# Gathers split into two parts per slot, z cut into high and low parts per tile, hot lookups respaced, MLP layers shifted by one piece

A Trainium2 kernel in raw Bass, reviewed for correctness before it was run.

## The reference

~~~python
import numpy as np
import jax
import jax.numpy as jnp
def _softmax(x, axis=-1):
    return jax.nn.softmax(x, axis=axis)
def _gelu(x):
    return jax.nn.gelu(x, approximate=True)
def _silu(x):
    return jax.nn.silu(x)
def _sigmoid(x):
    return jax.nn.sigmoid(x)
def _layernorm(x, axis=-1, eps=1e-05):
    m = jnp.mean(x, axis=axis, keepdims=True)
    v = jnp.var(x, axis=axis, keepdims=True)
    return (x - m) / jnp.sqrt(v + eps)
def _scatter_add(tgt, idx, src, axis=0):
    return tgt.at[idx].add(src)
def _segment_sum(src, seg, n):
    return jax.ops.segment_sum(src, seg, n)
kernel_name = 'mk_dlrm_tower_d1_rec_r8_764e8f'
def setup_inputs(seed: int=0):
    np.random.seed(seed)
    _w = jnp.asarray
    def _rec_inputs():
        import jax
        import jax.numpy as jnp
        _tk = jax.random.key(seed)
        ids = jnp.stack([jax.random.randint(jax.random.fold_in(_tk, 200 + f), (2048,), 0, v, jnp.int32) for f, v in enumerate([12500, 12500, 1000, 1000, 12500, 125000, 1000, 12500, 1000, 1000, 12500, 12500, 1000, 12500, 1250, 1000, 12500, 1250, 12500, 1000, 1250, 1250, 1000, 1000, 1000, 1000])], axis=1)
        tbl_0 = 0.05 * jax.random.normal(jax.random.fold_in(_tk, 500 + 0), (12500, 128), jnp.float32)
        tbl_1 = 0.05 * jax.random.normal(jax.random.fold_in(_tk, 500 + 1), (12500, 128), jnp.float32)
        tbl_2 = 0.05 * jax.random.normal(jax.random.fold_in(_tk, 500 + 2), (1000, 128), jnp.float32)
        tbl_3 = 0.05 * jax.random.normal(jax.random.fold_in(_tk, 500 + 3), (1000, 128), jnp.float32)
        tbl_4 = 0.05 * jax.random.normal(jax.random.fold_in(_tk, 500 + 4), (12500, 128), jnp.float32)
        tbl_5 = 0.05 * jax.random.normal(jax.random.fold_in(_tk, 500 + 5), (125000, 128), jnp.float32)
        tbl_6 = 0.05 * jax.random.normal(jax.random.fold_in(_tk, 500 + 6), (1000, 128), jnp.float32)
        tbl_7 = 0.05 * jax.random.normal(jax.random.fold_in(_tk, 500 + 7), (12500, 128), jnp.float32)
        tbl_8 = 0.05 * jax.random.normal(jax.random.fold_in(_tk, 500 + 8), (1000, 128), jnp.float32)
        tbl_9 = 0.05 * jax.random.normal(jax.random.fold_in(_tk, 500 + 9), (1000, 128), jnp.float32)
        tbl_10 = 0.05 * jax.random.normal(jax.random.fold_in(_tk, 500 + 10), (12500, 128), jnp.float32)
        tbl_11 = 0.05 * jax.random.normal(jax.random.fold_in(_tk, 500 + 11), (12500, 128), jnp.float32)
        tbl_12 = 0.05 * jax.random.normal(jax.random.fold_in(_tk, 500 + 12), (1000, 128), jnp.float32)
        tbl_13 = 0.05 * jax.random.normal(jax.random.fold_in(_tk, 500 + 13), (12500, 128), jnp.float32)
        tbl_14 = 0.05 * jax.random.normal(jax.random.fold_in(_tk, 500 + 14), (1250, 128), jnp.float32)
        tbl_15 = 0.05 * jax.random.normal(jax.random.fold_in(_tk, 500 + 15), (1000, 128), jnp.float32)
        tbl_16 = 0.05 * jax.random.normal(jax.random.fold_in(_tk, 500 + 16), (12500, 128), jnp.float32)
        tbl_17 = 0.05 * jax.random.normal(jax.random.fold_in(_tk, 500 + 17), (1250, 128), jnp.float32)
        tbl_18 = 0.05 * jax.random.normal(jax.random.fold_in(_tk, 500 + 18), (12500, 128), jnp.float32)
        tbl_19 = 0.05 * jax.random.normal(jax.random.fold_in(_tk, 500 + 19), (1000, 128), jnp.float32)
        tbl_20 = 0.05 * jax.random.normal(jax.random.fold_in(_tk, 500 + 20), (1250, 128), jnp.float32)
        tbl_21 = 0.05 * jax.random.normal(jax.random.fold_in(_tk, 500 + 21), (1250, 128), jnp.float32)
        tbl_22 = 0.05 * jax.random.normal(jax.random.fold_in(_tk, 500 + 22), (1000, 128), jnp.float32)
        tbl_23 = 0.05 * jax.random.normal(jax.random.fold_in(_tk, 500 + 23), (1000, 128), jnp.float32)
        tbl_24 = 0.05 * jax.random.normal(jax.random.fold_in(_tk, 500 + 24), (1000, 128), jnp.float32)
        tbl_25 = 0.05 * jax.random.normal(jax.random.fold_in(_tk, 500 + 25), (1000, 128), jnp.float32)
        _rk = jax.random.fold_in(_tk, 7)
        r_dense_features = -0.000520686 + 1.00062 * jax.random.normal(jax.random.fold_in(_rk, 101), (2048, 128), jnp.float32)
        W_top1 = 0.0405887 * jax.random.normal(jax.random.fold_in(_tk, 801), (607, 512), jnp.float32)
        W_top2 = 0.0441942 * jax.random.normal(jax.random.fold_in(_tk, 802), (512, 256), jnp.float32)
        W_top3 = 0.0625 * jax.random.normal(jax.random.fold_in(_tk, 803), (256, 1), jnp.float32)
        b_top1 = jnp.zeros((512,), jnp.float32)
        b_top2 = jnp.zeros((256,), jnp.float32)
        return (r_dense_features, ids, tbl_0, tbl_1, tbl_2, tbl_3, tbl_4, tbl_5, tbl_6, tbl_7, tbl_8, tbl_9, tbl_10, tbl_11, tbl_12, tbl_13, tbl_14, tbl_15, tbl_16, tbl_17, tbl_18, tbl_19, tbl_20, tbl_21, tbl_22, tbl_23, tbl_24, tbl_25, W_top1, b_top1, W_top2, b_top2, W_top3)
    r_dense_features, ids, tbl_0, tbl_1, tbl_2, tbl_3, tbl_4, tbl_5, tbl_6, tbl_7, tbl_8, tbl_9, tbl_10, tbl_11, tbl_12, tbl_13, tbl_14, tbl_15, tbl_16, tbl_17, tbl_18, tbl_19, tbl_20, tbl_21, tbl_22, tbl_23, tbl_24, tbl_25, W_top1, b_top1, W_top2, b_top2, W_top3 = _rec_inputs()
    def _L0_rec_setup():
        import jax, jax.numpy as jnp
        import numpy as np
        B, F, D = (2048, 26, 128)
        key = jax.random.key(seed)
        k1, k2 = jax.random.split(key)
        dense_features = jax.random.normal(k1, (B, D), dtype=jnp.float32)
        sparse_features = jax.random.normal(k2, (B, F, D), dtype=jnp.float32)
        return {'dense_features': dense_features, 'sparse_features': sparse_features}
    _L0_rec_all = _L0_rec_setup()
    _L0_rec_in = {k: v for k, v in _L0_rec_all.items() if k in ()}
    del _L0_rec_all
    return {'r_dense_features': r_dense_features, 'ids': ids, 'tbl_0': tbl_0, 'tbl_1': tbl_1, 'tbl_2': tbl_2, 'tbl_3': tbl_3, 'tbl_4': tbl_4, 'tbl_5': tbl_5, 'tbl_6': tbl_6, 'tbl_7': tbl_7, 'tbl_8': tbl_8, 'tbl_9': tbl_9, 'tbl_10': tbl_10, 'tbl_11': tbl_11, 'tbl_12': tbl_12, 'tbl_13': tbl_13, 'tbl_14': tbl_14, 'tbl_15': tbl_15, 'tbl_16': tbl_16, 'tbl_17': tbl_17, 'tbl_18': tbl_18, 'tbl_19': tbl_19, 'tbl_20': tbl_20, 'tbl_21': tbl_21, 'tbl_22': tbl_22, 'tbl_23': tbl_23, 'tbl_24': tbl_24, 'tbl_25': tbl_25, 'W_top1': W_top1, 'b_top1': b_top1, 'W_top2': W_top2, 'b_top2': b_top2, 'W_top3': W_top3}
def reference(r_dense_features, ids, tbl_0, tbl_1, tbl_2, tbl_3, tbl_4, tbl_5, tbl_6, tbl_7, tbl_8, tbl_9, tbl_10, tbl_11, tbl_12, tbl_13, tbl_14, tbl_15, tbl_16, tbl_17, tbl_18, tbl_19, tbl_20, tbl_21, tbl_22, tbl_23, tbl_24, tbl_25, W_top1, b_top1, W_top2, b_top2, W_top3):
    import jax
    import jax.numpy as jnp
    def _L0_rec_ref(dense_features, sparse_features):
        import jax, jax.numpy as jnp
        import numpy as np
        B, F, D = (2048, 26, 128)
        combined = jnp.concatenate([dense_features[:, None, :], sparse_features], axis=1)
        interactions = jnp.einsum('bfd,bgd->bfg', combined, combined)
        iu0, iu1 = np.triu_indices(F + 1, k=1)
        interactions_flat = interactions[:, iu0, iu1]
        return jnp.concatenate([dense_features, interactions_flat], axis=1)
    e = jnp.stack([tbl_0[ids[:, 0]], tbl_1[ids[:, 1]], tbl_2[ids[:, 2]], tbl_3[ids[:, 3]], tbl_4[ids[:, 4]], tbl_5[ids[:, 5]], tbl_6[ids[:, 6]], tbl_7[ids[:, 7]], tbl_8[ids[:, 8]], tbl_9[ids[:, 9]], tbl_10[ids[:, 10]], tbl_11[ids[:, 11]], tbl_12[ids[:, 12]], tbl_13[ids[:, 13]], tbl_14[ids[:, 14]], tbl_15[ids[:, 15]], tbl_16[ids[:, 16]], tbl_17[ids[:, 17]], tbl_18[ids[:, 18]], tbl_19[ids[:, 19]], tbl_20[ids[:, 20]], tbl_21[ids[:, 21]], tbl_22[ids[:, 22]], tbl_23[ids[:, 23]], tbl_24[ids[:, 24]], tbl_25[ids[:, 25]]], axis=1)
    z = _L0_rec_ref(r_dense_features, e)
    z = z.reshape(z.shape[0], -1)
    h = jnp.concatenate([z, r_dense_features], axis=1)
    h = jnp.maximum(h @ W_top1 + b_top1, 0.0)
    h = jnp.maximum(h @ W_top2 + b_top2, 0.0)
    y = h @ W_top3
    return y
_drawn_inputs = setup_inputs
def setup_inputs(seed=0):
    import zlib
    import numpy as np
    out = dict(_drawn_inputs(seed))
    spreads = {'b_top1': (0.0, 0.1), 'b_top2': (0.0, 0.1)}
    factors = {}
    for name, (base, spread) in spreads.items():
        noise = np.random.default_rng([zlib.crc32(name.encode()), seed]).standard_normal(out[name].shape)
        drawn = base * np.exp(spread * noise) if base else spread * noise
        out[name] = jnp.asarray(drawn.astype(out[name].dtype))
    for name, factor in factors.items():
        out[name] = (out[name] * factor).astype(out[name].dtype)
    return out
~~~

## The kernel before

This version passed the check below.

~~~python
from contextlib import ExitStack
import concourse.bass as bass
from concourse import mybir
F32 = mybir.dt.float32
F32R = mybir.dt.float32r
F16 = mybir.dt.float16
I32 = mybir.dt.int32
ALU = mybir.AluOpType
ACT = mybir.ActivationFunctionType
P = 128
HOT_TABLE = 1000
HOT_ROWS = 8
MAX_HOT = 6
DVE, SCALAR = 0, 1
def dlrm_tower(nc, dense, ids, tables, w1, b1, w2, b2, w3, y):
    B, D = dense.shape
    NF = len(tables)
    FEATS = NF + 1
    PAIRS = FEATS * NF // 2
    H1, H2 = w2.shape
    TILES = B // P
    UNITS = TILES // 2
    UNIT = 2 * P
    assert D == P and w1.shape[0] == 2 * D + PAIRS and TILES == 2 * UNITS
    HOT = [f for f in range(NF) if tables[f].shape[0] == HOT_TABLE][-MAX_HOT:]
    COLD = [f for f in range(NF) if f not in HOT]
    NH, NC = len(HOT), len(COLD)
    HOT_P = HOT_TABLE // HOT_ROWS
    HOT_RUNS = NH // 2
    STAGES = 5
    assert NH % 2 == 0 and HOT_P <= P
    turned_features = [0] + [f + 1 for f in COLD]
    slot_of = {f: n for n, f in enumerate(turned_features)}
    cold = []
    for f in turned_features:
        if cold and len(cold[-1]) < 4 and cold[-1][-1] == f - 1:
            cold[-1].append(f)
        else:
            cold.append([f])
    COLD_RUNS = [cold, cold[:-1] + [cold[-1][:1], cold[-1][1:]]]
    NCOLD = [len(runs) for runs in COLD_RUNS]
    TURNS = sum(NCOLD)
    assert len(cold[-1]) > 1 and (TURNS + HOT_RUNS) % 2 == 0
    PIECES = 8
    spaced = [[] for _ in range(PIECES)]
    for n in range(NCOLD[0]):
        spaced[n] += [("hot", n // 2)] * (n % 2 == 0 and n // 2 < HOT_RUNS) + [("cold", n)]
    eager = [[("hot", n) for n in range(HOT_RUNS)] + [("cold", 0)]] + [[("cold", n)] for n in range(1, NCOLD[0])]
    eager += [[]] * (PIECES - len(eager))
    second = [[("cold", n)] if n < NCOLD[1] else [] for n in range(PIECES)]
    assert NCOLD[1] <= PIECES
    def engine_of(kind, run):
        return DVE if kind == "cold" and run % 2 == 0 else SCALAR
    def number(first_unit):
        out, made = {}, [0, 0]
        for slot, plan in enumerate([eager if first_unit else spaced, second]):
            for piece in plan:
                for kind, run in piece:
                    who = engine_of(kind, run)
                    out[slot, kind, run] = (len(out) % 2, who, made[who])
                    made[who] += 1
        return out, made
    NUMBERED = {first: number(first)[0] for first in (True, False)}
    COPIES = number(False)[1]
    def is_first(u):
        return isinstance(u, int) and u == 0
    def plan_of(u, slot):
        return second if slot else eager if is_first(u) else spaced
    ROWS = 32
    GROUP = P // ROWS
    IN_BANK = 4
    GRAMS = 4
    COLS = FEATS - 1
    WIDE = GROUP * COLS
    Q = -(-COLS // GROUP)
    K1 = Q + 1
    M1, M2 = H1 // P, H2 // P
    HUSES = M1 + M2
    assert GRAMS * 2 * IN_BANK * GROUP == P and ROWS >= FEATS and IN_BANK * WIDE <= 512
    with ExitStack() as ctx:
        def sb(name, shape, dt=F32):
            return ctx.enter_context(nc.sbuf_tensor(name, shape, dt))
        def ps(name, shape, dt=F32):
            return ctx.enter_context(nc.psum_tensor(name, shape, dt))
        def sem(name):
            return ctx.enter_context(nc.semaphore(name))
        idx = sb("idx", [P, TILES + 2, NF], I32)
        idx_slot = sb("idx_slot", [P, 2, NF], I32)
        emb = sb("emb", [P, 2, NC + 1, D])
        ident = sb("ident", [P, P])
        xT = sb("xT", [P, 2, P, ROWS])
        denseT = sb("denseT", [P, UNIT])
        held = sb("held", [P, NH, P])
        hot = sb("hot", [HOT_P, NH, 2, HOT_ROWS, D], F32R)
        onehot = [sb(f"onehot{i}", [HOT_P, HOT_ROWS, UNIT], F32R) for i in range(2)]
        row_of = sb("row_of", [HOT_P, HOT_ROWS])
        hot_idx = sb("hot_idx", [P, TILES, NH])
        hot_idxT = sb("hot_idxT", [P, B], F16)
        pick = sb("pick", [P, NH, P], F16)
        with nc.sbuf_tensor("stage", [HOT_P, STAGES, HOT_ROWS * D], F32) as stage:
            pass
        z = sb("z", [P, Q, UNIT])
        z_high = sb("z_high", [P, K1, UNIT], F32R)
        z_low = sb("z_low", [P, K1, UNIT], F32R)
        with nc.sbuf_tensor("wz", [P, K1, H1], F32) as wz:
            pass
        wz_low = sb("wz_low", [P, K1, H1], F32R)
        wz_high = sb("wz_high", [P, K1, H1], F32R)
        with nc.sbuf_tensor("w2s", [P, M1, H2], F32) as w2s:
            pass
        w2_low = sb("w2_low", [P, M1, H2], F32R)
        w2_high = sb("w2_high", [P, M1, H2], F32R)
        w3s = sb("w3s", [P, M2])
        b1s = sb("b1s", [P, M1])
        b2s = sb("b2s", [P, M2])
        with nc.sbuf_tensor("wd2", [P, H1], F32) as wd2, nc.sbuf_tensor("ones", [P, P], F32) as ones:
            pass
        h1_high = sb("h1_high", [P, M1, UNIT], F32R)
        h1_low = sb("h1_low", [P, M1, UNIT], F32R)
        h1 = sb("h1", [P, 2, UNIT])
        h2 = sb("h2", [P, M2, UNIT])
        y_sb = sb("y_sb", [P, TILES])
        t_ps = [ps(f"t_ps{i}", [P, 4, P]) for i in range(2)]
        g_ps = [ps(f"g_ps{i}", [P, 2, 512]) for i in range(2)]
        h_ps = ps("h_ps", [P, 512])
        s_ps = ps("s_ps", [P, 2, UNIT])
        idx_landed = sem("idx_landed")
        dense_landed = [sem(f"dense_landed{s}") for s in range(2)]
        gathered = [sem(f"gathered{s}") for s in range(2)]
        table_landed = [sem(f"table_landed{s}") for s in range(STAGES)]
        w_landed = sem("w_landed")
        wd_landed = sem("wd_landed")
        bias_landed = sem("bias_landed")
        ones_set = sem("ones_set")
        ident_ready = sem("ident_ready")
        rows_numbered = sem("rows_numbered")
        idx_pad_zero = sem("idx_pad_zero")
        pads_zero = sem("pads_zero")
        hot_idxT_zero = sem("hot_idxT_zero")
        wz_zero = sem("wz_zero")
        wd_summed = sem("wd_summed")
        weights_high = sem("weights_high")
        weights_cut = sem("weights_cut")
        hot_idx_ready = sem("hot_idx_ready")
        hot_idx_turned = sem("hot_idx_turned")
        hot_idxT_ready = sem("hot_idxT_ready")
        pick_ready = sem("pick_ready")
        table_high = sem("table_high")
        table_cut = sem("table_cut")
        idx_copied = sem("idx_copied")
        slots_begun = sem("slots_begun")
        turned = sem("turned")
        spread = sem("spread")
        onehot_ready = sem("onehot_ready")
        looked_up = sem("looked_up")
        copied = [sem("copied_dve"), sem("copied_act")]
        held_moved = sem("held_moved")
        dense_high = sem("dense_high")
        dense_cut = sem("dense_cut")
        gram_done = sem("gram_done")
        z_dve = sem("z_dve")
        z_act = sem("z_act")
        z_high_cut = sem("z_high_cut")
        z_cut = sem("z_cut")
        h_done = sem("h_done")
        h_ready = sem("h_ready")
        h_low_cut = sem("h_low_cut")
        y_done = sem("y_done")
        y_copied = sem("y_copied")
        y_stored = sem("y_stored")
        block = ctx.enter_context(nc.Block())
        dense_tiles = dense.rearrange("(p t) d -> p t d", t=TILES)
        def weight_rows():
            out, row = [], D
            for f in range(COLS):
                for j in range(GROUP):
                    c0 = f + (j - f) % GROUP
                    n = -(-(COLS - c0) // GROUP)
                    if n > 0:
                        r0 = row + c0 - f
                        part = ROWS * j + f
                        out.append((wz[part:part + 1, c0 // GROUP:c0 // GROUP + n, :],
                                    w1[r0:r0 + GROUP * (n - 1) + 1:GROUP, :].rearrange("(o q) n -> o q n", o=1)))
                row += COLS - f
            return out
        LOADS = weight_rows()
        @block.sync
        def _(sp):
            sp.dma_start(idx[:, 0:TILES, :], ids.rearrange("(p t) f -> p t f", t=TILES)).then_inc(idx_landed, 16)
            def load_dense(t, slot):
                sp.dma_start(emb[:, slot, 0, :], dense_tiles[:, bass.ds(t, 1), :].rearrange("p o d -> p (o d)")
                             ).then_inc(dense_landed[slot], 16)
            def load_weights(n, of):
                for dst, src in LOADS[n::of]:
                    sp.dma_start(dst, src).then_inc(w_landed, 16)
            for h, f in enumerate(HOT):
                if h >= STAGES:
                    sp.wait_ge(table_cut, h - STAGES + 1)
                sp.dma_start(stage[:, h % STAGES, :], tables[f].rearrange("(p k) d -> p (k d)", k=HOT_ROWS)
                             ).then_inc(table_landed[h % STAGES], 16)
                if h == 1:
                    for slot in range(2):
                        load_dense(slot, slot)
            sp.wait_ge(wz_zero, 1)
            load_weights(0, 2)
            for slot in range(2):
                sp.wait_ge(turned, NCOLD[0] + slot * NCOLD[1])
                load_dense(2 + slot, slot)
                load_weights(1 + 2 * slot, 4)
            with sp.Fori(2, UNITS) as u:
                for slot in range(2):
                    sp.wait_ge(turned, TURNS * (u - 1) + NCOLD[0] + slot * NCOLD[1])
                    load_dense(2 * u + slot, slot)
            sp.wait_ge(y_copied, UNITS)
            sp.dma_start(y.rearrange("(p t) o -> p (t o)", t=TILES), y_sb[:]).then_inc(y_stored, 16)
            sp.wait_ge(y_stored, 16)
        @block.gpsimd
        def _(pool):
            pool.memset(ones[:], 1.0).then_inc(ones_set, 1)
            pool.wait_ge(ones_set, 1)
            pool.affine_select(out=ident[:], in_=ones[:], compare_op=ALU.is_equal, fill=0.0, base=0,
                               pattern=[[-1, P]], channel_multiplier=1).then_inc(ident_ready, 1)
            pool.iota(row_of[:], [[1, HOT_ROWS]], base=0, channel_multiplier=HOT_ROWS,
                      allow_small_or_imprecise_dtypes=True).then_inc(rows_numbered, 1)
            with pool.Fori(0, UNITS) as u:
                for slot in range(2):
                    pool.wait_ge(idx_copied, 2 * u + slot + 1)
                    pool.sem_inc(slots_begun, 1)
                    for c, f in enumerate(COLD):
                        pool.indirect_dma_start(
                            emb[:, slot, c + 1, :], None, tables[f][:, :],
                            bass.IndirectOffsetOnAxis(ap=idx_slot[:, slot, f:f + 1], axis=0)
                        ).then_inc(gathered[slot], 16)
        @block.tensor
        def _(pe):
            def spread_indices(u, c):
                if not (is_first(u) and c == 0):
                    pe.wait_ge(onehot_ready, NH * u + 2 * c)
                for n in range(2):
                    last = pe.matmul(s_ps[:, n, :], pick[:, 2 * c + n, :], hot_idxT[:, bass.ds(UNIT * u, UNIT)],
                                     start=True, stop=True)
                last.then_inc(spread, 1)
            def look_up(u, c, bank):
                for n in range(2):
                    h = 2 * c + n
                    if is_first(u):
                        pe.wait_ge(table_cut, h + 1)
                    pe.wait_ge(onehot_ready, NH * u + h + 1)
                    if n == 1 and c + 1 < HOT_RUNS:
                        spread_indices(u, c + 1)
                    out = t_ps[bank][:, 2 * n:2 * n + 2, :].rearrange("d a s -> d (a s)")
                    for part in (1, 0):
                        for k in range(HOT_ROWS):
                            last = pe.matmul(out, hot[:, h, part, k, :], onehot[n][:, k, :],
                                             start=(part == 1 and k == 0), stop=(part == 0 and k == HOT_ROWS - 1))
                    last.then_inc(looked_up, 1)
            def turn(u, slot, run, bank):
                if run == 0:
                    pe.wait_ge(dense_landed[slot], 16 * (u + 1))
                    pe.wait_ge(gathered[slot], 16 * NC * (u + 1))
                for n, f in enumerate(COLD_RUNS[slot][run]):
                    last = pe.transpose(t_ps[bank][:, n, :], emb[:, slot, slot_of[f], :], ident[:])
                last.then_inc(turned, 1)
            def fill(u, slot, kind, run):
                bank, _, _ = NUMBERED[is_first(u)][slot, kind, run]
                before = [k for k in NUMBERED[is_first(u)] if NUMBERED[is_first(u)][k][0] == bank]
                at = before.index((slot, kind, run))
                if at:
                    _, who, n = NUMBERED[is_first(u)][before[at - 1]]
                    pe.wait_ge(copied[who], COPIES[who] * u + n + 1)
                elif not is_first(u):
                    was = is_first(u - 1) if isinstance(u, int) else False
                    last = [k for k in NUMBERED[was] if NUMBERED[was][k][0] == bank][-1]
                    _, who, n = NUMBERED[was][last]
                    pe.wait_ge(copied[who], COPIES[who] * (u - 1) + n + 1)
                if kind == "hot":
                    look_up(u, run, bank)
                else:
                    turn(u, slot, run, bank)
            def gram(u, slot, i):
                m = 2 * GRAMS * u + GRAMS * slot + i // 2
                if i == 0:
                    for who in (DVE, SCALAR):
                        n = 1 + max(v[2] for k, v in NUMBERED[False].items() if k[0] <= slot and v[1] == who)
                        pe.wait_ge(copied[who], COPIES[who] * u + n)
                    if slot:
                        pe.wait_ge(held_moved, u + 1)
                if i % 2 == 0 and not (is_first(u) and slot == 0 and i < 4):
                    pe.wait_ge(z_dve, m - 1)
                    pe.wait_ge(z_act, m - 1)
                x = xT[:, slot]
                for n in range(IN_BANK):
                    s0 = GROUP * (IN_BANK * i + n)
                    last = pe.matmul(g_ps[i // 2 % 2][0:P - ROWS + FEATS, i % 2, n * WIDE:(n + 1) * WIDE],
                                     x[:, s0:s0 + GROUP, :].rearrange("d s f -> d (s f)")[:, 0:P - ROWS + FEATS],
                                     x[:, s0:s0 + GROUP, 1:FEATS], start=True, stop=True)
                if i % 2 == 1:
                    last.then_inc(gram_done, 1)
            def in_parts(out, w_high, w_low, x_high, x_low, start, stop):
                pe.matmul(out, w_low, x_high, start=start, stop=False)
                pe.matmul(out, w_high, x_low, start=False, stop=False)
                return pe.matmul(out, w_high, x_high, start=False, stop=stop)
            def layers(u, i):
                out = h_ps[:, 0:UNIT]
                if i < M1:
                    if i == 0:
                        if is_first(u):
                            pe.wait_ge(weights_cut, 2)
                            pe.wait_ge(bias_landed, 64)
                        else:
                            pe.wait_ge(y_copied, u)
                        pe.wait_ge(z_cut, u + 1)
                        pe.wait_ge(dense_cut, u + 1)
                    else:
                        pe.wait_ge(h_ready, HUSES * u + i)
                    cols = slice(P * i, P * (i + 1))
                    for q in range(K1):
                        last = in_parts(out, wz_high[:, q, cols], wz_low[:, q, cols], z_high[:, q, :],
                                        z_low[:, q, :], q == 0, q == K1 - 1)
                    last.then_inc(h_done, 1)
                elif i < HUSES:
                    cols = slice(P * (i - M1), P * (i - M1 + 1))
                    pe.wait_ge(h_ready, HUSES * u + i)
                    if i == M1:
                        pe.wait_ge(h_low_cut, M1 * (u + 1))
                    for k in range(M1):
                        last = in_parts(out, w2_high[:, k, cols], w2_low[:, k, cols], h1_high[:, k, :],
                                        h1_low[:, k, :], k == 0, k == M1 - 1)
                    last.then_inc(h_done, 1)
                elif i == PIECES - 1:
                    pe.wait_ge(h_ready, HUSES * (u + 1))
                    for tile in range(2):
                        for c in range(M2):
                            last = pe.matmul(h_ps[:, tile:tile + 1], h2[:, c, P * tile:P * (tile + 1)],
                                             w3s[:, c:c + 1], start=(c == 0), stop=(c == M2 - 1))
                    last.then_inc(y_done, 1)
            def step(u, slot, new=True, grams=True, unit=True, ahead=True):
                for i in range(PIECES):
                    if new:
                        for kind, run in plan_of(u, slot)[i]:
                            fill(u, slot, kind, run)
                    if grams:
                        gram(u if slot else u - 1, 1 - slot, i)
                    if new and ahead and slot and i == 4:
                        spread_indices(u + 1, 0)
                    if slot and unit:
                        layers(u - 1, i)
            pe.wait_ge(ident_ready, 1)
            pe.wait_ge(hot_idx_ready, 1)
            for t in range(TILES):
                c = t // 4
                last = pe.transpose(g_ps[c // 2][0:NH, c % 2, P * (t % 4):P * (t % 4 + 1)], hot_idx[:, t, :],
                                    ident[:])
            last.then_inc(hot_idx_turned, 1)
            pe.wait_ge(hot_idxT_ready, 1)
            pe.wait_ge(pick_ready, 1)
            spread_indices(0, 0)
            step(0, 0, grams=False)
            pe.wait_ge(pads_zero, 1)
            step(0, 1, unit=False)
            step(1, 0)
            step(1, 1)
            with pe.Fori(2, UNITS - 1) as u:
                step(u, 0)
                step(u, 1)
            step(UNITS - 1, 0)
            step(UNITS - 1, 1, ahead=False)
            step(UNITS, 0, new=False)
            step(UNITS, 1, new=False, grams=False)
        def copy_bank(engine, copy, u, slot, kind, run):
            bank, who, _ = NUMBERED[is_first(u)][slot, kind, run]
            if kind == "cold":
                engine.wait_ge(turned, TURNS * u + NCOLD[0] * slot + run + 1)
                runs = COLD_RUNS[slot][run]
                if run == 0:
                    if slot == 0 and not is_first(u):
                        engine.wait_ge(dense_cut, u)
                    copy(denseT[:, P * slot:P * (slot + 1)], t_ps[bank][:, 0, :])
                copy(xT[:, slot, :, runs[0]:runs[-1] + 1].rearrange("d s f -> d f s"),
                     t_ps[bank][:, 0:len(runs), :]).then_inc(copied[who], 1)
            else:
                engine.wait_ge(looked_up, NH * u + 2 * run + 2)
                f0, f1 = HOT[2 * run] + 1, HOT[2 * run + 1] + 1
                both = t_ps[bank][:].rearrange("d (h a) s -> d h a s", h=2)
                copy(xT[:, 0, :, f0:f1 + 1:f1 - f0].rearrange("d s f -> d f s"), both[:, :, 0, :])
                copy(held[:, 2 * run:2 * run + 2, :], both[:, :, 1, :]).then_inc(copied[who], 1)
        def copy_pairs(engine, copy, u, slot, m, members, done):
            engine.wait_ge(gram_done, 2 * GRAMS * u + GRAMS * slot + m + 1)
            g = g_ps[m % 2][:, :, 0:IN_BANK * WIDE].rearrange("r e (n s c) -> r e n s c", n=IN_BANK, s=GROUP)
            size = 2 * GROUP * IN_BANK
            s0 = P * slot + size * m
            zz = z[:, :, s0:s0 + size].rearrange("r q (e n s) -> r s e n q", e=2, s=GROUP)
            for s in members:
                for j in range(GROUP):
                    nq = -(-(COLS - j) // GROUP)
                    last = copy(zz[ROWS * j:ROWS * j + FEATS, s, :, :, 0:nq],
                                g[ROWS * s:ROWS * s + FEATS, :, :, s, j:j + GROUP * (nq - 1) + 1:GROUP])
            last.then_inc(done, 1)
        @block.vector
        def _(dve):
            dve.memset(idx[:, TILES:, :], 0).then_inc(idx_pad_zero, 1)
            dve.wait_ge(idx_landed, 16)
            for slot in range(2):
                dve.tensor_copy(idx_slot[:, slot, :], idx[:, slot, :]).then_inc(idx_copied, 1)
            for h, f in enumerate(HOT):
                last = dve.tensor_copy(hot_idx[:, :, h], idx[:, 0:TILES, f])
            last.then_inc(hot_idx_ready, 1)
            dve.memset(hot_idxT[:], 0.0).then_inc(hot_idxT_zero, 1)
            dve.wait_ge(ident_ready, 1)
            for h in range(NH):
                last = dve.tensor_copy(pick[:, h, :], ident[:, h:h + 1].to_broadcast([P, P]))
            last.then_inc(pick_ready, 1)
            dve.memset(wz[:], 0.0).then_inc(wz_zero, 1)
            def one_hot(u, h):
                dve.wait_ge(spread, HOT_RUNS * u + h // 2 + 1)
                if not (is_first(u) and h < 2):
                    dve.wait_ge(looked_up, NH * u + h - 1)
                here = s_ps[0:HOT_P, h % 2, :].unsqueeze(1).to_broadcast([HOT_P, HOT_ROWS, UNIT])
                rows = row_of[:].unsqueeze(2).to_broadcast([HOT_P, HOT_ROWS, UNIT])
                dve.tensor_tensor(onehot[h % 2][:], here, rows, ALU.is_equal).then_inc(onehot_ready, 1)
            def cut_table(h):
                dve.wait_ge(table_high, h + 1)
                part = hot[:, h].rearrange("p a k d -> p a (k d)")
                dve.tensor_tensor(part[:, 1, :], stage[:, h % STAGES, :], part[:, 0, :].bitcast(F32),
                                  ALU.subtract).then_inc(table_cut, 1)
            def cut_dense(u):
                dve.wait_ge(dense_high, u + 1)
                dve.tensor_tensor(z_low[:, Q, :], denseT[:], z_high[:, Q, :].bitcast(F32),
                                  ALU.subtract).then_inc(dense_cut, 1)
            def cut_z(u):
                dve.wait_ge(z_high_cut, u + 1)
                dve.tensor_tensor(z_low[:, 0:Q, :], z[:], z_high[:, 0:Q, :].bitcast(F32),
                                  ALU.subtract).then_inc(z_cut, 1)
            def step(u, slot, new=True, grams=True, unit=True, ahead=True):
                if slot == 0 and not is_first(u):
                    cut_dense(u - 1)
                if slot and unit:
                    cut_z(u - 1)
                for i in range(PIECES):
                    if new:
                        for kind, run in plan_of(u, slot)[i]:
                            if kind == "hot" and run + 1 < HOT_RUNS:
                                one_hot(u, 2 * run + 2)
                                if is_first(u):
                                    one_hot(u, 2 * run + 3)
                        if i and slot == 0 and not is_first(u):
                            for kind, run in plan_of(u, slot)[i - 1]:
                                if kind == "hot" and run + 1 < HOT_RUNS:
                                    one_hot(u, 2 * run + 3)
                        for kind, run in plan_of(u, slot)[i]:
                            if engine_of(kind, run) == DVE:
                                copy_bank(dve, dve.tensor_copy, u, slot, kind, run)
                    if grams and i % 2 == 1:
                        copy_pairs(dve, dve.tensor_copy, u if slot else u - 1, 1 - slot, i // 2, (0, 1), z_dve)
                    if new and i == NCOLD[slot] - 1:
                        dve.wait_ge(turned, TURNS * u + NCOLD[0] + slot * NCOLD[1])
                        dve.tensor_copy(idx_slot[:, slot, :], idx[:, bass.ds(2 * u + slot + 2, 1), :]
                                        .rearrange("p o f -> p (o f)")).then_inc(idx_copied, 1)
                    if slot and unit and i < M1:
                        dve.wait_ge(h_ready, HUSES * (u - 1) + i + 1)
                        dve.tensor_tensor(h1_low[:, i, :], h1[:, i % 2, :], h1_high[:, i, :].bitcast(F32),
                                          ALU.subtract).then_inc(h_low_cut, 1)
                    if new and ahead and slot and i >= PIECES - 2:
                        one_hot(u + 1, i - PIECES + 2)
            dve.wait_ge(rows_numbered, 1)
            cut_table(0)
            one_hot(0, 0)
            cut_table(1)
            one_hot(0, 1)
            for h in range(2, NH):
                cut_table(h)
            dve.wait_ge(idx_pad_zero, 1)
            dve.memset(xT[:, :, :, FEATS:ROWS], 0.0)
            dve.wait_ge(table_cut, NH)
            dve.memset(z[:], 0.0).then_inc(pads_zero, 1)
            step(0, 0, grams=False)
            dve.wait_ge(pads_zero, 1)
            step(0, 1, unit=False)
            dve.wait_ge(wd_landed, 32)
            dve.tensor_tensor(wz[:, Q, :], wz[:, Q, :], wd2[:], ALU.add).then_inc(wd_summed, 1)
            step(1, 0)
            dve.wait_ge(weights_high, 2)
            dve.tensor_tensor(wz_low[:], wz[:], wz_high[:].bitcast(F32), ALU.subtract).then_inc(weights_cut, 1)
            dve.tensor_tensor(w2_low[:], w2s[:], w2_high[:].bitcast(F32), ALU.subtract).then_inc(weights_cut, 1)
            step(1, 1)
            with dve.Fori(2, UNITS - 1) as u:
                step(u, 0)
                step(u, 1)
            step(UNITS - 1, 0)
            step(UNITS - 1, 1, ahead=False)
            step(UNITS, 0, new=False)
            step(UNITS, 1, new=False, grams=False)
        @block.scalar
        def _(act):
            act.dma_start(w2s[:], w2.rearrange("(m p) n -> p m n", p=P)).then_inc(bias_landed, 16)
            with nc.allow_non_contiguous_dma(reason="a few hundred words, once"):
                act.dma_start(b1s[:], b1.rearrange("(m p) -> p m", p=P)).then_inc(bias_landed, 16)
                act.dma_start(b2s[:], b2.rearrange("(m p) -> p m", p=P)).then_inc(bias_landed, 16)
                act.dma_start(w3s[:], w3.rearrange("(m p) o -> p (m o)", p=P)).then_inc(bias_landed, 16)
            act.dma_start(wd2[:], w1[D + PAIRS:2 * D + PAIRS, :]).then_inc(wd_landed, 16)
            def table_part(h):
                act.wait_ge(table_landed[h % STAGES], 16 * (h // STAGES + 1))
                act.copy(hot[:, h, 0].rearrange("p k d -> p (k d)"), stage[:, h % STAGES, :]).then_inc(table_high, 1)
            act.wait_ge(hot_idxT_zero, 1)
            act.wait_ge(hot_idx_turned, 1)
            for c in range(4):
                last = act.copy(hot_idxT[0:NH, 512 * c:512 * (c + 1)], g_ps[c // 2][0:NH, c % 2, :])
            last.then_inc(hot_idxT_ready, 1)
            for h in range(NH):
                table_part(h)
            act.wait_ge(wz_zero, 1)
            act.dma_start(wz[:, Q, :], w1[0:D, :]).then_inc(wd_landed, 16)
            def cut_dense(u):
                if not is_first(u):
                    act.wait_ge(h_done, HUSES * (u - 1) + M1)
                act.wait_ge(copied[DVE], COPIES[DVE] * u + NUMBERED[False][1, "cold", 0][2] + 1)
                act.copy(z_high[:, Q, :], denseT[:]).then_inc(dense_high, 1)
            def cut_z(u):
                act.wait_ge(z_dve, 2 * GRAMS * (u + 1))
                act.wait_ge(z_act, 2 * GRAMS * (u + 1))
                act.copy(z_high[:, 0:Q, :], z[:]).then_inc(z_high_cut, 1)
            def move_held(u):
                act.wait_ge(copied[SCALAR], COPIES[SCALAR] * u + 1 + max(
                    v[2] for k, v in NUMBERED[is_first(u)].items() if k[1] == "hot"))
                h = 0
                while h < NH:
                    n = 1
                    while h + n < NH and HOT[h + n] == HOT[h] + n:
                        n += 1
                    f0 = HOT[h] + 1
                    last = act.copy(xT[:, 1, :, f0:f0 + n].rearrange("d s f -> d f s"), held[:, h:h + n, :])
                    h += n
                last.then_inc(held_moved, 1)
            def layers(u, i):
                if i < HUSES:
                    act.wait_ge(h_done, HUSES * u + i + 1)
                    if i < M1:
                        if not (is_first(u) and i < 2):
                            act.wait_ge(h_low_cut, M1 * u + i - 1)
                        act.activation(h1_high[:, i, :], h_ps[:, 0:UNIT], ACT.Relu, bias=b1s[:, i:i + 1])
                        act.activation(h1[:, i % 2, :], h_ps[:, 0:UNIT], ACT.Relu,
                                       bias=b1s[:, i:i + 1]).then_inc(h_ready, 1)
                    else:
                        act.activation(h2[:, i - M1, :], h_ps[:, 0:UNIT], ACT.Relu,
                                       bias=b2s[:, i - M1:i - M1 + 1]).then_inc(h_ready, 1)
                elif i == PIECES - 1:
                    act.wait_ge(y_done, u + 1)
                    act.copy(y_sb[:, bass.ds(2 * u, 2)], h_ps[:, 0:2]).then_inc(y_copied, 1)
            def step(u, slot, new=True, grams=True, unit=True):
                if slot == 0 and not is_first(u):
                    cut_dense(u - 1)
                if slot and unit:
                    cut_z(u - 1)
                if slot and new:
                    move_held(u)
                for i in range(PIECES):
                    if new:
                        for kind, run in plan_of(u, slot)[i]:
                            if engine_of(kind, run) == SCALAR:
                                copy_bank(act, act.copy, u, slot, kind, run)
                    if grams and i % 2 == 1:
                        if slot and unit and i == 1:
                            act.wait_ge(z_cut, u)
                        copy_pairs(act, act.copy, u if slot else u - 1, 1 - slot, i // 2, (2, 3), z_act)
                    if slot and unit:
                        layers(u - 1, i)
            step(0, 0, grams=False)
            act.wait_ge(pads_zero, 1)
            step(0, 1, unit=False)
            step(1, 0)
            act.wait_ge(w_landed, 16 * len(LOADS))
            act.wait_ge(wd_summed, 1)
            act.copy(wz_high[:], wz[:]).then_inc(weights_high, 1)
            act.wait_ge(bias_landed, 64)
            act.copy(w2_high[:], w2s[:]).then_inc(weights_high, 1)
            step(1, 1)
            with act.Fori(2, UNITS - 1) as u:
                step(u, 0)
                step(u, 1)
            step(UNITS - 1, 0)
            step(UNITS - 1, 1)
            step(UNITS, 0, new=False)
            step(UNITS, 1, new=False, grams=False)
def kernel(**inputs):
    import numpy as _np
    import concourse.bacc as _bacc
    from concourse import mybir as _mybir
    from concourse.bass_utils import run_bass_kernel_spmd as _run
    nc = _bacc.Bacc("TRN2", target_bir_lowering=False, num_devices=1)
    arrays, aps = {}, {}
    for name, value in inputs.items():
        a = _np.ascontiguousarray(value)
        arrays[f"in_{name}"] = a
        aps[name] = nc.dram_tensor(f"in_{name}", a.shape, _mybir.dt.from_np(a.dtype), kind="ExternalInput").ap()
    n_tables = aps["ids"].shape[1]
    y = nc.dram_tensor("out_y", (aps["ids"].shape[0], 1), _mybir.dt.float32, kind="ExternalOutput").ap()
    dlrm_tower(nc, aps["r_dense_features"], aps["ids"], [aps[f"tbl_{f}"] for f in range(n_tables)],
               aps["W_top1"], aps["b_top1"], aps["W_top2"], aps["b_top2"], aps["W_top3"], y)
    r = _run(nc, [arrays], core_ids=[0])
    return r.results[0]["out_y"]
~~~

## The change

The change smooths the software pipeline of the tower. Each slot's embedding gathers split into two parts with their own semaphores, so the next unit's first rows can be fetched once the first three transpose runs are done, and PE can start before the second part lands. The split of z into float32r high and low parts is done per 128-row tile, half of it one step earlier. The hot lookups sit at pieces 0, 3 and 6, and the MLP layers move one piece later so that their inputs are ready when PE reaches them.

~~~diff
--- before.py
+++ after.py
@@ -39,13 +39,18 @@
             cold.append([f])
     COLD_RUNS = [cold, cold[:-1] + [cold[-1][:1], cold[-1][1:]]]
     NCOLD = [len(runs) for runs in COLD_RUNS]
     TURNS = sum(NCOLD)
+    FIRST = NCOLD[0] // 2
+    GATHERS = [[f - 1 for run in cold[:FIRST] for f in run if f], [f - 1 for run in cold[FIRST:] for f in run]]
     assert len(cold[-1]) > 1 and (TURNS + HOT_RUNS) % 2 == 0
+    SPAN = [slice(fields[0], fields[-1] + 1) for fields in GATHERS]
     PIECES = 8
     spaced = [[] for _ in range(PIECES)]
+    for n in range(HOT_RUNS):
+        spaced[3 * n].append(("hot", n))
     for n in range(NCOLD[0]):
-        spaced[n] += [("hot", n // 2)] * (n % 2 == 0 and n // 2 < HOT_RUNS) + [("cold", n)]
+        spaced[n].append(("cold", n))
     eager = [[("hot", n) for n in range(HOT_RUNS)] + [("cold", 0)]] + [[("cold", n)] for n in range(1, NCOLD[0])]
     eager += [[]] * (PIECES - len(eager))
     second = [[("cold", n)] if n < NCOLD[1] else [] for n in range(PIECES)]
     assert NCOLD[1] <= PIECES
@@ -125,9 +130,9 @@
         h_ps = ps("h_ps", [P, 512])
         s_ps = ps("s_ps", [P, 2, UNIT])
         idx_landed = sem("idx_landed")
         dense_landed = [sem(f"dense_landed{s}") for s in range(2)]
-        gathered = [sem(f"gathered{s}") for s in range(2)]
+        gathered = [[sem(f"gathered{s}_{part}") for part in range(2)] for s in range(2)]
         table_landed = [sem(f"table_landed{s}") for s in range(STAGES)]
         w_landed = sem("w_landed")
         wd_landed = sem("wd_landed")
         bias_landed = sem("bias_landed")
@@ -147,9 +152,9 @@
         pick_ready = sem("pick_ready")
         table_high = sem("table_high")
         table_cut = sem("table_cut")
         idx_copied = sem("idx_copied")
-        slots_begun = sem("slots_begun")
+        parts_begun = sem("parts_begun")
         turned = sem("turned")
         spread = sem("spread")
         onehot_ready = sem("onehot_ready")
         looked_up = sem("looked_up")
@@ -223,15 +228,16 @@
             pool.iota(row_of[:], [[1, HOT_ROWS]], base=0, channel_multiplier=HOT_ROWS,
                       allow_small_or_imprecise_dtypes=True).then_inc(rows_numbered, 1)
             with pool.Fori(0, UNITS) as u:
                 for slot in range(2):
-                    pool.wait_ge(idx_copied, 2 * u + slot + 1)
-                    pool.sem_inc(slots_begun, 1)
-                    for c, f in enumerate(COLD):
-                        pool.indirect_dma_start(
-                            emb[:, slot, c + 1, :], None, tables[f][:, :],
-                            bass.IndirectOffsetOnAxis(ap=idx_slot[:, slot, f:f + 1], axis=0)
-                        ).then_inc(gathered[slot], 16)
+                    for part in range(2):
+                        pool.wait_ge(idx_copied, 4 * u + 2 * slot + part + 1)
+                        pool.sem_inc(parts_begun, 1)
+                        for f in GATHERS[part]:
+                            pool.indirect_dma_start(
+                                emb[:, slot, slot_of[f + 1], :], None, tables[f][:, :],
+                                bass.IndirectOffsetOnAxis(ap=idx_slot[:, slot, f:f + 1], axis=0)
+                            ).then_inc(gathered[slot][part], 16)
         @block.tensor
         def _(pe):
             def spread_indices(u, c):
                 if not (is_first(u) and c == 0):
@@ -256,9 +262,11 @@
                     last.then_inc(looked_up, 1)
             def turn(u, slot, run, bank):
                 if run == 0:
                     pe.wait_ge(dense_landed[slot], 16 * (u + 1))
-                    pe.wait_ge(gathered[slot], 16 * NC * (u + 1))
+                if run in (0, FIRST):
+                    part = run // FIRST
+                    pe.wait_ge(gathered[slot][part], 16 * len(GATHERS[part]) * (u + 1))
                 for n, f in enumerate(COLD_RUNS[slot][run]):
                     last = pe.transpose(t_ps[bank][:, n, :], emb[:, slot, slot_of[f], :], ident[:])
                 last.then_inc(turned, 1)
             def fill(u, slot, kind, run):
@@ -308,9 +316,9 @@
                             pe.wait_ge(weights_cut, 2)
                             pe.wait_ge(bias_landed, 64)
                         else:
                             pe.wait_ge(y_copied, u)
-                        pe.wait_ge(z_cut, u + 1)
+                        pe.wait_ge(z_cut, 2 * (u + 1))
                         pe.wait_ge(dense_cut, u + 1)
                     else:
                         pe.wait_ge(h_ready, HUSES * u + i)
                     cols = slice(P * i, P * (i + 1))
@@ -326,9 +334,9 @@
                     for k in range(M1):
                         last = in_parts(out, w2_high[:, k, cols], w2_low[:, k, cols], h1_high[:, k, :],
                                         h1_low[:, k, :], k == 0, k == M1 - 1)
                     last.then_inc(h_done, 1)
-                elif i == PIECES - 1:
+                else:
                     pe.wait_ge(h_ready, HUSES * (u + 1))
                     for tile in range(2):
                         for c in range(M2):
                             last = pe.matmul(h_ps[:, tile:tile + 1], h2[:, c, P * tile:P * (tile + 1)],
@@ -340,12 +348,12 @@
                         for kind, run in plan_of(u, slot)[i]:
                             fill(u, slot, kind, run)
                     if grams:
                         gram(u if slot else u - 1, 1 - slot, i)
-                    if new and ahead and slot and i == 4:
+                    if new and ahead and slot and i == 0:
                         spread_indices(u + 1, 0)
-                    if slot and unit:
-                        layers(u - 1, i)
+                    if slot and unit and i:
+                        layers(u - 1, i - 1)
             pe.wait_ge(ident_ready, 1)
             pe.wait_ge(hot_idx_ready, 1)
             for t in range(TILES):
                 c = t // 4
@@ -400,9 +408,10 @@
         def _(dve):
             dve.memset(idx[:, TILES:, :], 0).then_inc(idx_pad_zero, 1)
             dve.wait_ge(idx_landed, 16)
             for slot in range(2):
-                dve.tensor_copy(idx_slot[:, slot, :], idx[:, slot, :]).then_inc(idx_copied, 1)
+                for part in range(2):
+                    dve.tensor_copy(idx_slot[:, slot, SPAN[part]], idx[:, slot, SPAN[part]]).then_inc(idx_copied, 1)
             for h, f in enumerate(HOT):
                 last = dve.tensor_copy(hot_idx[:, :, h], idx[:, 0:TILES, f])
             last.then_inc(hot_idx_ready, 1)
             dve.memset(hot_idxT[:], 0.0).then_inc(hot_idxT_zero, 1)
@@ -426,17 +435,19 @@
             def cut_dense(u):
                 dve.wait_ge(dense_high, u + 1)
                 dve.tensor_tensor(z_low[:, Q, :], denseT[:], z_high[:, Q, :].bitcast(F32),
                                   ALU.subtract).then_inc(dense_cut, 1)
-            def cut_z(u):
-                dve.wait_ge(z_high_cut, u + 1)
-                dve.tensor_tensor(z_low[:, 0:Q, :], z[:], z_high[:, 0:Q, :].bitcast(F32),
+            def cut_z(u, tile):
+                cols = slice(P * tile, P * (tile + 1))
+                dve.wait_ge(z_high_cut, 2 * u + tile + 1)
+                dve.tensor_tensor(z_low[:, 0:Q, cols], z[:, :, cols], z_high[:, 0:Q, cols].bitcast(F32),
                                   ALU.subtract).then_inc(z_cut, 1)
             def step(u, slot, new=True, grams=True, unit=True, ahead=True):
                 if slot == 0 and not is_first(u):
                     cut_dense(u - 1)
+                    cut_z(u - 1, 0)
                 if slot and unit:
-                    cut_z(u - 1)
+                    cut_z(u - 1, 1)
                 for i in range(PIECES):
                     if new:
                         for kind, run in plan_of(u, slot)[i]:
                             if kind == "hot" and run + 1 < HOT_RUNS:
@@ -451,18 +462,20 @@
                             if engine_of(kind, run) == DVE:
                                 copy_bank(dve, dve.tensor_copy, u, slot, kind, run)
                     if grams and i % 2 == 1:
                         copy_pairs(dve, dve.tensor_copy, u if slot else u - 1, 1 - slot, i // 2, (0, 1), z_dve)
-                    if new and i == NCOLD[slot] - 1:
-                        dve.wait_ge(turned, TURNS * u + NCOLD[0] + slot * NCOLD[1])
-                        dve.tensor_copy(idx_slot[:, slot, :], idx[:, bass.ds(2 * u + slot + 2, 1), :]
+                    if new and i in (FIRST - 1, NCOLD[slot] - 1):
+                        part = int(i >= FIRST)
+                        dve.wait_ge(turned, TURNS * u + NCOLD[0] * slot + i + 1)
+                        dve.tensor_copy(idx_slot[:, slot, SPAN[part]], idx[:, bass.ds(2 * u + slot + 2, 1), SPAN[part]]
                                         .rearrange("p o f -> p (o f)")).then_inc(idx_copied, 1)
-                    if slot and unit and i < M1:
-                        dve.wait_ge(h_ready, HUSES * (u - 1) + i + 1)
-                        dve.tensor_tensor(h1_low[:, i, :], h1[:, i % 2, :], h1_high[:, i, :].bitcast(F32),
+                    if slot and unit and 0 < i <= M1:
+                        c = i - 1
+                        dve.wait_ge(h_ready, HUSES * (u - 1) + c + 1)
+                        dve.tensor_tensor(h1_low[:, c, :], h1[:, c % 2, :], h1_high[:, c, :].bitcast(F32),
                                           ALU.subtract).then_inc(h_low_cut, 1)
-                    if new and ahead and slot and i >= PIECES - 2:
-                        one_hot(u + 1, i - PIECES + 2)
+                    if new and ahead and slot and i in (2, 4):
+                        one_hot(u + 1, i // 2 - 1)
             dve.wait_ge(rows_numbered, 1)
             cut_table(0)
             one_hot(0, 0)
             cut_table(1)
@@ -514,12 +527,13 @@
                 if not is_first(u):
                     act.wait_ge(h_done, HUSES * (u - 1) + M1)
                 act.wait_ge(copied[DVE], COPIES[DVE] * u + NUMBERED[False][1, "cold", 0][2] + 1)
                 act.copy(z_high[:, Q, :], denseT[:]).then_inc(dense_high, 1)
-            def cut_z(u):
-                act.wait_ge(z_dve, 2 * GRAMS * (u + 1))
-                act.wait_ge(z_act, 2 * GRAMS * (u + 1))
-                act.copy(z_high[:, 0:Q, :], z[:]).then_inc(z_high_cut, 1)
+            def cut_z(u, tile):
+                act.wait_ge(z_dve, GRAMS * (2 * u + tile + 1))
+                act.wait_ge(z_act, GRAMS * (2 * u + tile + 1))
+                cols = slice(P * tile, P * (tile + 1))
+                act.copy(z_high[:, 0:Q, cols], z[:, :, cols]).then_inc(z_high_cut, 1)
             def move_held(u):
                 act.wait_ge(copied[SCALAR], COPIES[SCALAR] * u + 1 + max(
                     v[2] for k, v in NUMBERED[is_first(u)].items() if k[1] == "hot"))
                 h = 0
@@ -542,29 +556,30 @@
                                        bias=b1s[:, i:i + 1]).then_inc(h_ready, 1)
                     else:
                         act.activation(h2[:, i - M1, :], h_ps[:, 0:UNIT], ACT.Relu,
                                        bias=b2s[:, i - M1:i - M1 + 1]).then_inc(h_ready, 1)
-                elif i == PIECES - 1:
+                else:
                     act.wait_ge(y_done, u + 1)
                     act.copy(y_sb[:, bass.ds(2 * u, 2)], h_ps[:, 0:2]).then_inc(y_copied, 1)
             def step(u, slot, new=True, grams=True, unit=True):
                 if slot == 0 and not is_first(u):
                     cut_dense(u - 1)
+                    cut_z(u - 1, 0)
                 if slot and unit:
-                    cut_z(u - 1)
+                    cut_z(u - 1, 1)
                 if slot and new:
                     move_held(u)
                 for i in range(PIECES):
                     if new:
                         for kind, run in plan_of(u, slot)[i]:
                             if engine_of(kind, run) == SCALAR:
                                 copy_bank(act, act.copy, u, slot, kind, run)
                     if grams and i % 2 == 1:
-                        if slot and unit and i == 1:
-                            act.wait_ge(z_cut, u)
+                        if i == 1 and not is_first(u) and not (slot == 0 and isinstance(u, int) and u == 1):
+                            act.wait_ge(z_cut, 2 * u - 1 if slot else 2 * u - 2)
                         copy_pairs(act, act.copy, u if slot else u - 1, 1 - slot, i // 2, (2, 3), z_act)
-                    if slot and unit:
-                        layers(u - 1, i)
+                    if slot and unit and i:
+                        layers(u - 1, i - 1)
             step(0, 0, grams=False)
             act.wait_ge(pads_zero, 1)
             step(0, 1, unit=False)
             step(1, 0)
~~~

## The check

The check is the build for the chip, then a run in the instruction-level simulator with its race detector on. The run must end, and the outputs must be finite and agree with the reference within bounds. The ways it can end:

A. it passes
B. a data race: two accesses to the same memory (SBUF, PSUM or DRAM) that nothing orders, a PSUM bank conflict among them
C. a semaphore race: a wait that different increments can meet, or an increment or clear that is not ordered with a wait and can change what the wait sees
D. deadlock or hang: instructions wait on each other for ever, whether the build finds the cycle, the simulator stops, or the run times out
E. NaN or inf turns up in an output or on the way
F. wrong values: finite, but they differ from the reference by more than the check allows
G. a read of memory that was never written or still holds another tile's data, or an access out of bounds
H. the build refuses the kernel: no space, an operand or instruction that the hardware rules do not allow, or a check of the builder such as low-precision accumulation
I. the chip stops the program with an error

## The review, before the run

Constants used below: NH=6, NC=20, NCOLD=[6,7], TURNS=13, FIRST=3. GATHERS hold tables 0–10 (11 of them) and 11–14, 16–18, 20, 21 (9). SPAN is 0:11 and 11:22. COPIES are DVE 7 and ACT 9.

**z, z_high, z_low (highest risk).**
- `cut_z(u-1, 0)` now runs at the start of step(u,0). PE read z_high and z_low last in layers(u-2, 0..3). ACT's preceding `cut_dense(u-1)` waits h_done ≥ 6(u-2)+4, which covers its z_high write. DVE inherits the order through z_high_cut.
- ACT's read of tile t waits z_dve and z_act ≥ 4(2u+t+1). Each slot adds 4 to both, so the counts are exact.
- z rewritten by ACT: step(u,1) writes tile 0, last read by DVE's cut number 2u-1, and the wait is 2u-1. Step(u,0) writes tile 1, last read by cut 2u-2, and the wait is 2u-2. The skipped cases (u=0, and u=1 slot 0) have no earlier reader.
- z rewritten by DVE: its own `wait_ge(z_high_cut, 2 * u + tile + 1)` already proves that ACT's read finished.
- While one engine reads a tile, the other may write the other tile. The bytes are disjoint but interleaved. The passing version already had DVE and ACT writing interleaved columns of z together, so such patterns are told apart.
- PE waits z_cut ≥ 2(u+1), which is both tiles. The final unit reaches 16.
- z, z_high and z_low overlay the freed `stage`. ACT waited pads_zero, which follows table_cut=6, before the earlier cut_z(0,0).

**Gathers, idx_slot, emb.**
- idx_copied: 4 initially, then 4 per unit. Pool waits 4u+2slot+part+1, in the order in which DVE increments.
- DVE overwrites part 0 of idx_slot after three turns. PE waited gathered[slot][0] ≥ 176(u+1) at run 0, so those gathers have read their indices.
- Part 1 is overwritten after the last run. PE waited gathered[slot][1] ≥ 144(u+1) at run 3.
- emb slots 1–11 are read by runs 0–2, and 12–20 by runs 3 on, in both slots' run lists. A gather never overwrites an unread row.
- Each part's semaphore is waited for its full sum before the next unit can increment it.
- idx_slot columns 22–25 stay unwritten. No gather uses them.

**Hot lookups and t_ps banks.**
- The ACT order hot0, cold1, hot1, cold3, cold5, hot2 matches numbers 0–5. DVE's cold0, 2, 4 match 0–2. Banks still alternate over 16 fills.
- one_hot 2,3 run at pieces 0,1 and 4,5 at pieces 3,4. hot1 at piece 3 needs 2 and 3; hot2 at piece 6 needs 4 and 5. No cycle.
- The early `spread_indices(u+1, 0)` waits onehot_ready ≥ 6(u+1). All of those are issued in step(u,0), so s_ps is free.
- one_hot(u+1, 0/1) at pieces 2 and 4 waits looked_up 6u+5 and 6u+6. PE reaches both at piece 6 of step(u,0).
- `move_held` waits for ACT copy 9u+6, which is hot2. gram(u,0) waits for the same copy.

**Layers.** PE and ACT both call index i-1 for i=1..7, so 0..6, and 6 takes the `else` branch. DVE cuts c=i-1 at pieces 1–4. PE needs all four at piece 5. ACT's wait of 4u+i-1 before reusing h1 is met two pieces earlier, or in the previous unit for i = 0 and 1. y_copied ends at 8, as sync expects.

**Deadlock at step starts.** DVE waits for ACT's cuts, and ACT waits for copies DVE made in the previous step. PE's previous step needs nothing from either engine's new step.

**Build and numerics.** Arithmetic, buffers and PSUM use are unchanged; two semaphores are added. Least trusted is `.rearrange("p o f -> p (o f)")` on `idx[:, bass.ds(...), SPAN[part]]`. It now merges a size-1 dimension of stride 26 with a run of 11. The `w3.rearrange("(m p) o -> p (m o)")` that already built merges a unit dimension without matching strides, so this should build too.

Chances: A 0.87, B 0.04, C 0.01, D 0.03, E 0.005, F 0.015, G 0.01, H 0.015, I 0.005.
Forecast: A

## The result

The version passed the check.

## Why

The pass agrees with a design in which every moved access has a matching count. The run confirms the whole; the order of each pair below comes from reading the code.

**z, z_high and z_low.** ACT now cuts tile 0 at the start of step(u, 0) and tile 1 at the start of step(u, 1).
- It waits `act.wait_ge(z_dve, GRAMS * (2 * u + tile + 1))`, and the same for `z_act`. Each slot adds GRAMS = 4 to each semaphore, so the waits are exact.
- PE's last reads of the old z_high are layer-1 matmuls of unit u-2. The `cut_dense(u - 1)` just before waits `h_done` for 6(u-2)+4, which covers them.
- DVE inherits that order through `z_high_cut`.

PE starts layer 1 only at `pe.wait_ge(z_cut, 2 * (u + 1))`, when both tiles are cut. Had the old `u + 1` stayed, unit 0 could have started after tile 0 alone.

**Refilling z.** ACT waits `2 * u - 1 if slot else 2 * u - 2`.
- In step(u, 1) it rewrites tile 0, last read by DVE's cut number 2(u-2+1)+1 = 2u-1.
- In step(u, 0) it rewrites tile 1, last read by cut number 2(u-2)+2 = 2u-2.
- A value one smaller in either branch would no longer name the last reader. DVE's program order gives a second order for the same pair: ACT's cut at the head of the step waits on `z_dve` for pair copies that DVE issues after that read.

**Gathers.** DVE increments `idx_copied` four times at the start and four times a unit. Pool waits `4 * u + 2 * slot + part + 1` in the same order.
- DVE refills the first 11 index columns after three turns. PE passed `gathered[slot][0]` ≥ 176(u+1) before the first of them, so the old gathers have finished with those columns.
- Apart from the dense row in slot 0, runs 0 to 2 hold emb slots 1 to 11, exactly the first part's targets. Runs 3 on hold 12 to 20.
- The semaphore per part is essential. With one per slot, first-part gathers of the next unit can start before the second part of this unit has landed, and their increments could meet its wait.

**Hot lookups.** The numbering follows the new `spaced` list, so PE, DVE and ACT count the same copies. There are 13 + 3 = 16 fills a unit, and the bank parity repeats. `spread_indices(u + 1, 0)` at piece 0 waits `onehot_ready` ≥ 6(u+1), and all of those are issued by the end of step(u, 0): one-hots 0 and 1 of unit u before that step, the other four in it. `one_hot(u + 1, 0)` and `one_hot(u + 1, 1)` wait `looked_up` 6u+5 and 6u+6, so no one-hot buffer is overwritten while PE reads it.

**Layers.** PE and ACT both call `layers(u - 1, i - 1)` for i = 1 to 7, giving 0 to 6. Index 6 equals HUSES and takes the new `else`. Keeping `elif i == PIECES - 1` would have skipped the last layer and left the final `y_copied` wait unmet.

**Progress.** DVE's cut waits for ACT's cut at the head of the same step. ACT's cut waits for pair copies placed in the previous step, so the waits do not close a cycle.

The evidence does not show which waits are strictly needed: no run leaves one out, and the slips above are not run. It gives no timing either, so whether the change is faster is open.

## On a chip

The code lets DVE and ACT read one Gram bank at once, on partitions 0–63 and 64–127; the Trainium skill's page "PSUM — Partial Sum Buffer" reports different quadrants of a bank as clean on trn2, which supports this split, but no chip run of this kernel is shown. The skill's page "SBUF — State Buffer" says VectorE's two-port modes can hold up the descriptors of gathers issued from GpSimd, so the gain from splitting the gathers is open there. Chip precision of the float32r products also rests on nothing shown.

## The review in hindsight

The forecast was right. The deciding step was to name, for each tile of z, the last reader and its number in `z_cut`: "Step(u,1) writes tile 0, last read by DVE's cut number 2u-1, and the wait is 2u-1." The other half, 2u-2 for tile 1, was checked the same way, and so were the skipped early cases.

The second deciding step matched index columns, gather targets and transpose runs part by part (0–10 to slots 1–11, the rest to 12–20) and saw that each part's semaphore is fully waited for before it is raised again.

The place marked as least trusted, the `.rearrange("p o f -> p (o f)")` on the sliced `idx`, was a fair one: the merged unit dimension no longer has a matching stride. The comparison with the `w3` load, where the unit dimension is the inner one, gave a reason from code that had already built, and the build accepted it.

The deadlock paragraph is short for a change that moves cuts to the head of a step on two engines, but its claim holds when the steps are written out. One slip is harmless: the review says that all the one-hots `spread_indices(u + 1, 0)` waits for are issued in step(u,0), but numbers 0 and 1 of unit u are issued before it.

## What to carry to other kernels

When one transfer or cut is split into parts, recount every wait on its semaphore and give each part of a transfer that can restart early, before another part's wait is met, its own semaphore; the skill's page "DMA: Bandwidth & Descriptors" reports stale reads when two DMAs in flight share one and the later one's increments can fill the count that a wait for the earlier one names. For each part, name the last reader of the old contents and number its increment, then compare that number with the writer's wait. When work moves by one loop piece, move it on every engine that counts it and recheck the branch that picks the last piece.
